# Shorter closing chain for the hyperbolic layer, and the residual read back pair by pair during the mean loop

A Trainium2 kernel in raw Bass, reviewed for correctness before it was run.

## The reference

~~~python
import numpy as np
import jax
import jax.numpy as jnp
def _softmax(x, axis=-1):
    return jax.nn.softmax(x, axis=axis)
def _gelu(x):
    return jax.nn.gelu(x, approximate=True)
def _silu(x):
    return jax.nn.silu(x)
def _sigmoid(x):
    return jax.nn.sigmoid(x)
def _layernorm(x, axis=-1, eps=1e-05):
    m = jnp.mean(x, axis=axis, keepdims=True)
    v = jnp.var(x, axis=axis, keepdims=True)
    return (x - m) / jnp.sqrt(v + eps)
def _scatter_add(tgt, idx, src, axis=0):
    return tgt.at[idx].add(src)
def _segment_sum(src, seg, n):
    return jax.ops.segment_sum(src, seg, n)
kernel_name = 'mk_adj_preln_d2_adj_r2_a82a8f'
def setup_inputs(seed: int=0):
    np.random.seed(seed)
    _w = jnp.asarray
    def _rec_inputs():
        import jax
        import jax.numpy as jnp
        _gk = jax.random.key(seed)
        x = -0.0005207 + 1.001 * jax.random.normal(jax.random.fold_in(_gk, 1), (4096, 256), jnp.float32)
        _a = jax.random.bernoulli(jax.random.fold_in(_gk, 2), 0.00390625, (4096, 4096))
        _a = jnp.logical_or(_a, jnp.swapaxes(_a, -1, -2))
        _a = jnp.logical_or(_a, jnp.eye(4096, dtype=bool))
        _af = _a.astype(jnp.float32)
        _af = _af * jax.random.uniform(jax.random.fold_in(_gk, 3), (4096, 4096), jnp.float32, 0.05, 5.41998)
        adj = _af
        return (x, adj)
    x, adj = _rec_inputs()
    def _L0_gnn_setup():
        import jax, jax.numpy as jnp
        import numpy as np
        N = 2048
        DIM_IN = 256
        DIM_Q = 256
        DIM_K = 256
        N_GRAPHS = 32
        key = jax.random.key(seed)
        ks = jax.random.split(key, 9)
        x = jax.random.normal(ks[0], (N, DIM_IN), dtype=jnp.float32)
        b = jax.random.normal(ks[1], (N, N), dtype=jnp.float32)
        edge_encoding = jax.random.normal(ks[2], (N, N), dtype=jnp.float32)
        ptr = jnp.arange(N_GRAPHS + 1, dtype=jnp.int64) * (N // N_GRAPHS)
        s_in = 1.0 / np.sqrt(DIM_IN)
        Wq = jax.random.normal(ks[3], (DIM_Q, DIM_IN), dtype=jnp.float32) * s_in
        bq = jnp.zeros((DIM_Q,), dtype=jnp.float32)
        Wk = jax.random.normal(ks[4], (DIM_K, DIM_IN), dtype=jnp.float32) * s_in
        bk = jnp.zeros((DIM_K,), dtype=jnp.float32)
        Wv = jax.random.normal(ks[5], (DIM_K, DIM_IN), dtype=jnp.float32) * s_in
        bv = jnp.zeros((DIM_K,), dtype=jnp.float32)
        return {'x': x, 'b': b, 'edge_encoding': edge_encoding, 'ptr': ptr, 'Wq': Wq, 'bq': bq, 'Wk': Wk, 'bk': bk, 'Wv': Wv, 'bv': bv}
    _L0_gnn_all = _L0_gnn_setup()
    _L0_gnn_in = {k: v for k, v in _L0_gnn_all.items() if k in ('ptr', 'Wq', 'bq', 'Wk', 'bk', 'Wv', 'bv')}
    del _L0_gnn_all
    def _L1_gnn_setup():
        import jax, jax.numpy as jnp
        import numpy as np
        KAPPA = -1.0
        EPS = 1e-10
        N, D_IN, D_OUT = (4096, 256, 256)
        def _artan_k(x):
            sc = np.sqrt(-KAPPA)
            return jnp.arctanh(jnp.clip(sc * x, -1.0 + 1e-07, 1.0 - 1e-07)) / sc
        def _tan_k(x):
            sc = np.sqrt(-KAPPA)
            return jnp.tanh(sc * x) / sc
        def _clamp_abs(x, eps=EPS):
            return jnp.where(x >= 0, 1.0, -1.0) * jnp.maximum(jnp.abs(x), eps)
        def _norm(x):
            return jnp.sqrt(jnp.maximum(jnp.sum(x * x, axis=-1, keepdims=True), EPS * EPS))
        def mobius_matvec(W, x):
            x_norm = _norm(x)
            mx = x @ W
            mx_norm = _norm(mx)
            res = _tan_k(mx_norm / x_norm * _artan_k(x_norm)) * (mx / mx_norm)
            return jnp.where(mx_norm <= EPS, 0.0, res)
        def mobius_scalar_mul(r, x):
            x_norm = _norm(x)
            return _tan_k(r * _artan_k(x_norm)) * (x / x_norm)
        def weighted_midpoint_lincomb(A, X):
            gamma = jnp.maximum(2.0 / (1.0 + KAPPA * jnp.sum(X * X, axis=-1, keepdims=True)), 1e-15)
            denom = _clamp_abs(A @ (gamma - 1.0))
            nom = A @ (gamma * X)
            two_mean = nom / denom
            sq = jnp.sum(two_mean * two_mean, axis=-1, keepdims=True)
            a_mean = two_mean / (1.0 + jnp.sqrt(jnp.maximum(1.0 + KAPPA * sq, EPS)))
            alpha = jnp.sum(A, axis=-1, keepdims=True)
            return mobius_scalar_mul(alpha, a_mean)
        def logmap0(x):
            xn = _norm(x)
            return _artan_k(xn) * x / xn
        def expmap0(u):
            un = _norm(u)
            return _tan_k(un) * u / un
        key = jax.random.key(seed)
        k1, k2, k3 = jax.random.split(key, 3)
        X = jax.random.normal(k1, (N, D_IN), dtype=jnp.float32) * 0.001
        A_hat = jax.random.uniform(k2, (N, N), dtype=jnp.float32) / N
        W = jax.random.normal(k3, (D_IN, D_OUT), dtype=jnp.float32) * 0.01
        return {'X': X, 'A_hat': A_hat, 'W': W}
    _L1_gnn_all = _L1_gnn_setup()
    _L1_gnn_in = {k: v for k, v in _L1_gnn_all.items() if k in ('W',)}
    del _L1_gnn_all
    return {'x': x, 'adj': adj, 'L0_gnn_ptr': _L0_gnn_in['ptr'], 'L0_gnn_Wq': _L0_gnn_in['Wq'], 'L0_gnn_bq': _L0_gnn_in['bq'], 'L0_gnn_Wk': _L0_gnn_in['Wk'], 'L0_gnn_bk': _L0_gnn_in['bk'], 'L0_gnn_Wv': _L0_gnn_in['Wv'], 'L0_gnn_bv': _L0_gnn_in['bv'], 'L1_gnn_W': _L1_gnn_in['W']}
def reference(x, adj, L0_gnn_ptr, L0_gnn_Wq, L0_gnn_bq, L0_gnn_Wk, L0_gnn_bk, L0_gnn_Wv, L0_gnn_bv, L1_gnn_W):
    import jax
    import jax.numpy as jnp
    def _L0_gnn_ref(x, b, edge_encoding, ptr, Wq, bq, Wk, bk, Wv, bv):
        import jax, jax.numpy as jnp
        import numpy as np
        N = 2048
        DIM_IN = 256
        DIM_Q = 256
        DIM_K = 256
        N_GRAPHS = 32
        n = x.shape[0]
        graph_id = jnp.searchsorted(ptr, jnp.arange(n), side='right') - 1
        mask = graph_id[:, None] == graph_id[None, :]
        query = x @ Wq.T + bq
        key = x @ Wk.T + bk
        value = x @ Wv.T + bv
        scale = 1.0 / jnp.sqrt(jnp.float32(query.shape[-1]))
        a = jnp.where(mask, query @ key.T * scale, 0.0)
        scores = (a + b + edge_encoding) * jnp.where(mask, 1.0, -1000000.0)
        softmax = jax.nn.softmax(scores, axis=-1) * mask
        return softmax @ value
    def _L1_gnn_ref(X, A_hat, W):
        import jax, jax.numpy as jnp
        import numpy as np
        KAPPA = -1.0
        EPS = 1e-10
        N, D_IN, D_OUT = (4096, 256, 256)
        def _artan_k(x):
            sc = np.sqrt(-KAPPA)
            return jnp.arctanh(jnp.clip(sc * x, -1.0 + 1e-07, 1.0 - 1e-07)) / sc
        def _tan_k(x):
            sc = np.sqrt(-KAPPA)
            return jnp.tanh(sc * x) / sc
        def _clamp_abs(x, eps=EPS):
            return jnp.where(x >= 0, 1.0, -1.0) * jnp.maximum(jnp.abs(x), eps)
        def _norm(x):
            return jnp.sqrt(jnp.maximum(jnp.sum(x * x, axis=-1, keepdims=True), EPS * EPS))
        def mobius_matvec(W, x):
            x_norm = _norm(x)
            mx = x @ W
            mx_norm = _norm(mx)
            res = _tan_k(mx_norm / x_norm * _artan_k(x_norm)) * (mx / mx_norm)
            return jnp.where(mx_norm <= EPS, 0.0, res)
        def mobius_scalar_mul(r, x):
            x_norm = _norm(x)
            return _tan_k(r * _artan_k(x_norm)) * (x / x_norm)
        def weighted_midpoint_lincomb(A, X):
            gamma = jnp.maximum(2.0 / (1.0 + KAPPA * jnp.sum(X * X, axis=-1, keepdims=True)), 1e-15)
            denom = _clamp_abs(A @ (gamma - 1.0))
            nom = A @ (gamma * X)
            two_mean = nom / denom
            sq = jnp.sum(two_mean * two_mean, axis=-1, keepdims=True)
            a_mean = two_mean / (1.0 + jnp.sqrt(jnp.maximum(1.0 + KAPPA * sq, EPS)))
            alpha = jnp.sum(A, axis=-1, keepdims=True)
            return mobius_scalar_mul(alpha, a_mean)
        def logmap0(x):
            xn = _norm(x)
            return _artan_k(xn) * x / xn
        def expmap0(u):
            un = _norm(u)
            return _tan_k(un) * u / un
        XW = mobius_matvec(W, X)
        AXW = weighted_midpoint_lincomb(A_hat, XW)
        return expmap0(jax.nn.relu(logmap0(AXW)))
    h = jnp.maximum(_layernorm(x, axis=-1), 0.0)
    x = x + _L0_gnn_ref(h, adj, adj, L0_gnn_ptr, L0_gnn_Wq, L0_gnn_bq, L0_gnn_Wk, L0_gnn_bk, L0_gnn_Wv, L0_gnn_bv)
    h = jnp.maximum(_layernorm(x, axis=-1), 0.0)
    x = x + _L1_gnn_ref(h, adj, L1_gnn_W)
    return x
_drawn_inputs = setup_inputs
def setup_inputs(seed=0):
    import zlib
    import numpy as np
    out = dict(_drawn_inputs(seed))
    spreads = {'L0_gnn_bq': (0.0, 0.8), 'L0_gnn_bk': (0.0, 0.8), 'L0_gnn_bv': (0.0, 0.1)}
    factors = {}
    for name, (base, spread) in spreads.items():
        noise = np.random.default_rng([zlib.crc32(name.encode()), seed]).standard_normal(out[name].shape)
        drawn = base * np.exp(spread * noise) if base else spread * noise
        out[name] = jnp.asarray(drawn.astype(out[name].dtype))
    for name, factor in factors.items():
        out[name] = (out[name] * factor).astype(out[name].dtype)
    return out
~~~

## The kernel before

This version passed the check below.

Parts that the change does not touch are left out, as marked.

~~~python
import concourse.bass as bass
from concourse import mybir
from contextlib import ExitStack
from dataclasses import dataclass
F32 = mybir.dt.float32
BF16 = mybir.dt.bfloat16
F32R = mybir.dt.float32r
I32 = mybir.dt.int32
ALU = mybir.AluOpType
ACT = mybir.ActivationFunctionType
AX = mybir.AxisListType
P = 128
LN_EPS = 1e-5
FAR = -1.0e6
EPS = 1e-10
CLIP = 1.0 - 1e-7
TINY_ARG = 0.25
PUSHED_OUT = 1.0e30
UPPER_BANK = (5, 0)
POINT_FUNCTIONS = [(ACT.Sqrt, "squares", "roots"), (ACT.Ln, 5, 5), (ACT.Tanh, 3, 3)]
FINISH_FUNCTIONS = [(ACT.Sqrt, "squares", "roots"), (ACT.Ln, 5, 5), (ACT.Tanh, 2, 2), (ACT.Ln, 5, 5),
                    (ACT.Tanh, 1, 3)]
FINISH_CHUNKS = (1, 2, 4, 5, 7)
FIRST_BATCH = 24
@dataclass
class Step:
    n: object
    m: object
    par: int
    mp: int
    def plus(self, d):
        over = (self.par + d) // 2
        return Step(self.n + d, self.m + over, (self.par + d) % 2, (self.mp + over) % 2)
    def tile(self, half):
        return self.m + half * self.par
def step_at(n):
    return Step(n, n // 2, n % 2, (n // 2) % 2)
def graph_layers_kernel(nc, x, adj, ptr, Wq, bq, Wk, bk, Wv, bv, W, out):
    N, D = x.shape
    T = N // P
    HT = T // 2
    KD = D // P
    CH = 512
    BPC = CH // P
    NG = N // CH
    HALF = N // 2
    HC = HALF // CH
    NPTR = ptr.shape[0]
    QD = 4
    RB = P // QD
    QC = N // QD
    NQ = 4
    CC = QC // NQ
    KB = CC // RB
    PAIRS = HT // 2
    EARLY = PAIRS - 2
    XW = D + 2
    HALFWAY = HT // 2
    FIRST_CHUNKS = [(t, q) for q in range(NQ) for t in range(2)]
    HALF_SCALE = 0.5 / float(D) ** 0.5
    x_g = x.rearrange("(g j p) d -> g p j d", p=P, j=BPC)
    x_halves = x.rearrange("(h s p) d -> s p h d", p=P, h=2)
    adj_t = adj.rearrange("(t p) n -> t p n", p=P)
    adj_q = adj.rearrange("(t s r) (a f) -> t s a r f", s=QD, r=RB, a=QD)
    out_g = out.rearrange("(g j p) d -> g p j d", p=P, j=BPC)
    ctx = ExitStack()
    with ctx:
        def sb(name, shape, dt=F32):
            return ctx.enter_context(nc.sbuf_tensor(name, shape, dt))
        def sem(name):
            return ctx.enter_context(nc.semaphore(name))
        x1_dram = nc.dram_tensor("x1_scratch", [N, XW], F32, kind="Internal").ap()
        x1_halves = x1_dram.rearrange("(h s p) d -> s p h d", p=P, h=2)
        x1_norms = x1_dram.rearrange("(a m u c) d -> a m c u d", a=QD, m=PAIRS, u=QD)
        w1 = sb("w1", [P, KD, D])
        bqk = sb("bqk", [P, 2, KD])
        junk = sb("junk", [P, 4, D], BF16)
        ident = sb("ident", [P, P])
        ident_b = sb("ident_b", [P, P], BF16)
        ones_b = sb("ones_b", [P, P], BF16)
        graph_col = sb("graph_col", [P, T])
        row_no = sb("row_no", [P, T])
        row_no_i = sb("row_no_i", [P, T], I32)
        ptr_i = sb("ptr_i", [P, NPTR], I32)
        ptr_f = sb("ptr_f", [P, NPTR])
        in_upper = sb("in_upper", [P, NPTR])
        below_end = sb("below_end", [P, NPTR])
        borders = sb("borders", [P, HT])
        border_hit = sb("border_hit", [P, HT])
        checks = sb("checks", [P, 4])
        fast = sb("fast", [P, 1], I32)
# ... lines 92 to 105 left out
        mean_sq = sb("mean_sq", [P, 3, T])
        roots = sb("roots", [P, 3, T])
        alpha = sb("alpha", [P, T])
        v = [sb(f"v{i}", [P, T]) for i in range(9)]
        rec = sb("rec", [P, T])
# ... lines 111 to 160 left out
        hT_hi = place("hT_hi", [P, 2, KD, CH], "scores", 0, F32R)
        hT_lo = place("hT_lo", [P, 2, KD, CH], "scores", 2 * KD * CH * 4, F32R)
        wT_hi = place("wT_hi", [P, 3, KD, D], "adjL", N * 4 + 2 * BPC * D * 4, F32R)
        wT_lo = place("wT_lo", [P, 3, KD, D], "small", 0, F32R)
        adjL = place("adjL", [P, 2, N], "adjL")
        adjU = place("adjU", [P, N], "adjU")
        scores = place("scores", [P, 2, HALF], "scores")
        mask_c = place("mask_c", [P, CH], "scores")
        factor_c = place("factor_c", [P, CH], "scores", CH * 4)
        near_c = place("near_c", [P, CH], "scores", 2 * CH * 4)
        X_hi = place("X_hi", [P, T, XW], "keys", 0, F32R)
        X_lo = place("X_lo", [P, T, XW], "keys", T * XW * 4, F32R)
        adjT_hi = [place(f"adjT_hi{i}", [P, KB, P], "scores", i * KB * P * 4, F32R) for i in range(4)]
        adjT_lo = [place(f"adjT_lo{i}", [P, KB, P], "keys", 2 * T * XW * 4 + i * KB * P * 4, F32R) for i in range(3)]
        adjT_lo.append(place("adjT_lo3", [P, KB, P], "graph", 0, F32R))
        res = place("res", [P, T, XW], "adjU")
        turned_2 = place("turned_2", [P, KB * P], "small", 47 * P * 4)
        x1_all = place("x1_all", [P, T, D], "qx")
        qx_v = qx[:, :, :].rearrange("p (g j) c -> p g j c", j=BPC)
        quarters = lambda a: a.rearrange("p (u m) -> p u m", u=QD)
        EARLY_COLS = (slice(None), slice(None), slice(0, EARLY))
        LAST_COLS = (slice(None), slice(None), slice(EARLY, PAIRS))
        msq_slots = quarters(point_sq[:, 2])
        qx_slots = qx[:, :, :].rearrange("p (u m) c -> p u m c", u=QD)
        norms_slots = norms_in[:, :, :].rearrange("p (u m) w -> p u m w", u=QD)
        val_v = values[:, :, :].rearrange("p (g j) d -> p g j d", j=BPC)
        keysL_t = keysL[:, :, :].rearrange("p k (t c) -> p k t c", c=P)
        graph_t = graph_row[:, :].rearrange("p (t c) -> p t c", c=P)
        adjL_t = adjL[:, :, :].rearrange("p a (t c) -> p a t c", c=P)
        adjL_q = adjL[:, :, :].rearrange("p a (s f) -> p a s f", s=QD)
        def psum(name, banks):
            return ctx.enter_context(nc.psum_tensor(name, [P, banks * CH], F32))
        bank0, bank12, bank34, bank5, bank67 = (
            psum(name, n) for name, n in (("bank0", 1), ("bank12", 2), ("bank34", 2), ("bank5", 1), ("bank67", 2)))
        bank = [bank0[:, :], bank12[:, 0:CH], bank12[:, CH:2 * CH], bank34[:, 0:CH], bank34[:, CH:2 * CH],
                bank5[:, :], bank67[:, 0:CH], bank67[:, CH:2 * CH]]
        turned = [bank12[:, :], bank34[:, :], turned_2[:, :], bank67[:, :]]
# ... lines 198 to 257 left out
        g_mask = sem("general_exp_masked")
        s_f = sem("factor_step")
        s_fa = sem("factor_function")
        s_msq = sem("squares_of_pair_kept")
# ... lines 262 to 273 left out
        d_scaled = sem("mean_scaled")
        s_x1_all = sem("x1_back")
        s_out_first = sem("first_out_groups_ready")
        s_out = sem("last_out_groups_ready")
# ... lines 278 to 311 left out
        def _(sp):
# ... lines 313 to 329 left out
            def x_pair(s):
                wait(sp, s_x1, 2 * s.n - 2)
                sp.dma_start(xt[:, s.par], x_halves[s.tile(HALFWAY)]).then_inc(s_xt[s.par], 16)
            def x1_store(s):
                sp.wait_ge(s_csq, s.n + 1)
                sp.dma_start(x1_halves[s.tile(HALFWAY)], x1[:, :, :]).then_inc(s_x1_out, 16)
# ... lines 336 to 347 left out
            with sp.If(flag > 0):
# ... lines 349 to 352 left out
                def step(s):
                    nxt = s.plus(1)
                    if not is_step(s, HT - 1):
                        sp.wait_ge(s_qk_used, (HC + 1) * s.n + HC)
                        sp.dma_start(adjU[:, HALF:N], adj_t[nxt.tile(HALFWAY) + HT][:, HALF:N]).then_inc(s_window, 16)
                        wait(sp, s_expL, s.n)
                        sp.dma_start(adjL[:, nxt.par], adj_t[nxt.tile(HALFWAY)]).then_inc(s_adjL[nxt.par], 16)
# ... lines 360 to 362 left out
                    if not is_step(s, HT - 1):
                        sp.wait_ge(s_expB, s.n + 1)
                        sp.sem_inc(s_sync_seen, 1)
                        sp.dma_start(adjU[:, 0:HALF], adj_t[nxt.tile(HALFWAY) + HT][:, 0:HALF]).then_inc(s_beside, 16)
# ... lines 367 to 377 left out
            with sp.Else():
                sp.wait_ge(s_v_ps, 2 * NG)
                def pair(s):
                    x_pair(s)
                    for slot in range(2):
                        wait(sp, s_pT_ps, (2 * s.n + slot) * NG)
                        sp.dma_start(adjL[:, 0], adj_t[s.tile(HALFWAY) + HT * slot]).then_inc(g_adj, 16)
                    x1_store(s)
                steps(sp, pair)
                for m in range(PAIRS):
                    norms_back(m, HT)
                sp.wait_ge(s_mx, HT)
                mean_adj(0, 0)
                mean_adj(1, 1)
            def mean_adj_next(t, par):
                sp.wait_ge(d_turned, place_of(t, NQ - 1) + 1)
                mean_adj(t + 2, par)
            sp.wait_ge(s_x1_out, 16 * HT)
            sp.wait_ge(s_lo, T)
            for t in range(2):
                mean_adj_next(t, t)
                for part in range(2 * t, 2 * t + 2):
                    sp.dma_start(x1_all[:, part * HT // 2:(part + 1) * HT // 2, :],
                                 x1_dram[part * N // 4:(part + 1) * N // 4, 0:D].rearrange("(t p) d -> p t d", p=P))\
                      .then_inc(s_x1_all, 16)
            with sp.Fori(1, HT - 1) as i:
                for par in range(2):
                    mean_adj_next(2 * i + par, par)
            for g in range(NG):
                if g * BPC < FIRST_BATCH:
                    sp.wait_ge(s_out_first, g + 1)
                else:
                    sp.wait_ge(s_out, g + 1 - FIRST_BATCH // BPC)
                sp.dma_start(out_g[g], res[:, g * BPC:(g + 1) * BPC, 0:D]).then_inc(s_stored, 16)
            sp.wait_ge(s_stored, 16 * NG)
        @block.gpsimd
        def _(pool):
            pool.iota(row_no_i[:, :], pattern=[[P, T]], base=0, channel_multiplier=1).then_inc(s_rows, 1)
            pool.memset(ident[:, :], 0.0).then_inc(s_ident, 1)
            pool.memset(ones_b[:, :], 1.0).then_inc(s_ident, 1)
            pool.wait_ge(s_ident, 2)
            pool.affine_select(out=ident[:, :], in_=ident[:, :], compare_op=ALU.not_equal, fill=1.0, base=0,
                               pattern=[[-1, P]], channel_multiplier=1).then_inc(s_ident, 1)
            pool.wait_ge(s_kq, 2 * KD * NG // 2 + KD)
            pool.wait_ge(s_fast, 1)
            flag = pool.value_load(fast[0:1, 0:1], min_val=0, max_val=1)
            def stage(t):
                always(pool)
                pool.tensor_copy(q_hi[:, :, :].rearrange("p k c -> p (k c)"), qx[:, t, 0:D])
                pool.drain()
                pool.tensor_tensor(q_lo[:, :, :].rearrange("p k c -> p (k c)"), qx[:, t, 0:D],
                                   q_hi[:, :, :].rearrange("p k c -> p (k c)").bitcast(F32), ALU.subtract)\
                    .then_inc(s_q, 1)
            def stage_low(t):
                always(pool)
                pool.tensor_copy(q_low[:, :, :].rearrange("p k c -> p (k c)"), qx[:, t, 0:D]).then_inc(s_q, 1)
            with pool.If(flag > 0):
                def stage_pair(s):
                    wait(pool, s_qk, (HC + 1) * s.n)
                    stage(s.tile(HALFWAY) + HT)
                    stage_low(s.tile(HALFWAY))
                def step(s):
                    if not is_step(s, HT - 1):
                        stage_pair(s.plus(1))
                    pool.wait_ge(s_own, s.n + 1)
                    always(pool)
                    pool.tensor_tensor(own[:, s.par, :], own[:, s.par, :], same[:, s.par, :], ALU.mult)\
                        .then_inc(s_own_m, 1)
                stage_pair(step_at(0))
                pool.wait_ge(s_kq, 2 * KD * NG)
                steps(pool, step)
            with pool.Else():
                def pair(s):
                    for slot in range(2):
                        wait(pool, g_qk, NG * (2 * s.n + slot))
                        stage(s.tile(HALFWAY) + HT * slot)
                        stage_low(s.tile(HALFWAY) + HT * slot)
                steps(pool, pair)
            pool.wait_ge(s_x1_all, 16 * 4)
            for t in range(FIRST_BATCH):
                pool.wait_ge(d_scaled, t + 1)
                last = pool.tensor_tensor(res[:, t, 0:D], res[:, t, 0:D], x1_all[:, t, :], ALU.add)
                if t % BPC == BPC - 1:
                    last.then_inc(s_out_first, 1)
        @block.tensor
        def _(pe):
            pe.wait_ge(s_ident, 3)
            pe.wait_ge(s_w, 16 * 3)
            for n in range(3):
                for h in range(KD):
                    for k in range(KD):
                        last = pe.transpose(bank[2 + n][:, k * D + h * P:k * D + (h + 1) * P],
                                            w_raw[:, n, h, k * P:(k + 1) * P], ident[:, :])
                last.then_inc(s_wt_ps, 1)
            def graph_numbers(g):
                pe.wait_ge(s_diag, g + 1)
                pe.wait_ge(s_kq, 4 * g + 1)
# ... lines 475 to 489 left out
            hT_parts, wT_parts = (hT_hi, hT_lo), (wT_hi, wT_lo)
            every = slice(None)
            def project(g, par):
                pe.wait_ge(s_hT, KD * (g + 1))
# ... lines 494 to 548 left out
            with pe.If(flag > 0):
                def scores_of(s):
                    pe.wait_ge(s_q, 2 * s.n + 2)
                    for c in range(HC + 1):
                        b = 1 + (s.par * (HC + 1) + c) % 2
                        wait(pe, s_qk_used, (HC + 1) * s.n + c - 1)
                        for k in range(KD):
# ... lines 556 to 558 left out
                            else:
                                last = pe.matmul(bank[b][:, 0:P], q_low[:, k, :], keysL_t[:, k, s.tile(HALFWAY), :],
# ... lines 561 to 576 left out
                def weigh(s, c):
# ... lines 578 to 586 left out
                    else:
                        wait(pe, s_x1, 2 * s.n)
                        last = pe.matmul(bank[6][:, 0:D], probT[:, b, 0, :], values[:, s.tile(HALFWAY), :], start=True,
# ... lines 590 to 675 left out
        def _(act):
            def deviation(g):
                act.wait_ge(s_var, g + 1)
                act.activation(rstd[:, :], mv[:, :, 1], ACT.Sqrt, bias=ln_eps[:, 0:1]).then_inc(s_std, 1)
            def relu_h(g, par):
                act.wait_ge(s_hT_ps, g + 1)
# ... lines 682 to 741 left out
            def asked():
                done[0] += 1
                act.wait_ge(s_f, done[0])
            def point_function(n, cols):
                asked()
                fn, src, dst = POINT_FUNCTIONS[n]
                if src == "squares":
                    for a in range(3):
                        last = act.activation(quarters(roots[:, a])[cols], quarters(point_sq[:, a])[cols], fn)
                    last.then_inc(s_fa, 1)
                else:
# ... lines 753 to 823 left out
            with act.Else():
# ... lines 825 to 850 left out
                points_high(3)
            def function(fn, src, dst, squares, cols):
                asked()
                if src == "squares":
                    act.activation(roots[:, :, cols], squares[:, :, cols], fn).then_inc(s_fa, 1)
                else:
                    act.activation(v[dst][:, cols], v[src][:, cols], fn).then_inc(s_fa, 1)
# ... lines 858 to 909 left out
            for fn, src, dst in FINISH_FUNCTIONS:
                function(fn, src, dst, mean_sq, slice(FIRST_BATCH, T))
        @block.vector
        def _(dve):
# ... lines 914 to 929 left out
            def low_h(g, par):
                for k in range(KD):
                    dve.wait_ge(s_hT_hi, KD * g + k + 1)
                    dve.scalar_tensor_tensor(out=hT_lo[:, par, k, :], in0=bank[k][:, :], scalar=0.0,
                                             in1=hT_hi[:, par, k, :].bitcast(F32), op0=ALU.max,
                                             op1=ALU.subtract).then_inc(s_hT, 1)
            dve.memset(ln_eps[:, :], LN_EPS)
# ... lines 937 to 952 left out
            dve.wait_ge(s_small, 16 * 5)
            dve.tensor_scalar(bqk[:, 0], bqk[:, 0], HALF_SCALE, None, ALU.mult).then_inc(s_const, 1)
            statistics(1, 1)
            normalise(1, 1)
# ... lines 957 to 963 left out
            dve.tensor_tensor(border_eq[:, :, :], borders[:, :].unsqueeze(2).to_broadcast([P, HT, NPTR]),
                              ptr_f[:, :].unsqueeze(1).to_broadcast([P, HT, NPTR]), ALU.is_equal)
            dve.tensor_scalar(in_upper[:, :], ptr_f[:, :], float(HALF), None, ALU.is_gt)
            dve.tensor_scalar(below_end[:, :], ptr_f[:, :], float(N), None, ALU.is_lt)
            dve.drain()
            dve.tensor_reduce(border_hit[:, :], border_eq[:, :, :], AX.X, ALU.max)
            dve.tensor_tensor(in_upper[:, :], in_upper[:, :], below_end[:, :], ALU.mult)
            dve.drain()
# ... lines 972 to 975 left out
            dve.drain()
            dve.tensor_scalar(fast[:, :], checks[:, 2:3], float(HT), None, ALU.is_ge).then_inc(s_fast, 1)
            def diagonal(g):
                wait(dve, s_grow_ps, g - 1)
                for j in range(BPC):
                    t = g * BPC + j
                    last = dve.tensor_scalar(diag[:, g % 2, j * P:(j + 1) * P], ident_b[:, :],
                                             graph_col[:, t:t + 1], None, ALU.mult)
                last.then_inc(s_diag, 1)
            def project(g, par):
# ... lines 986 to 1011 left out
            def centre(s):
# ... lines 1013 to 1022 left out
                for slot in range(2):
                    dve.tensor_scalar(cent[:, slot], x1[:, slot, 0:D], mv1[:, slot, 0:1], 0.0, ALU.subtract, ALU.max)\
                       .then_inc(s_cent, 1)
            taken = [0]
            def function_done():
                taken[0] += 1
                dve.wait_ge(s_fa, taken[0])
            def ts(o, a, s1, s2, op0, op1=ALU.bypass):
                last = dve.tensor_scalar(o, a, s1, s2, op0, op1) if s2 is not None else dve.tensor_scalar(o, a, s1, None, op0)
                return last
            def tt(o, a, b, op):
                return dve.tensor_tensor(o, a, b, op)
            def artanh_start(a, t1, t2):
                ts(t1, a, -1.0, 1.0, ALU.mult, ALU.add)
                ts(t2, a, 1.0, None, ALU.add)
                dve.drain()
                dve.reciprocal(t1, t1)
                dve.drain()
                tt(t1, t1, t2, ALU.mult).then_inc(s_f, 1)
            def artanh_series(a, t2, t3):
                tt(t2, a, a, ALU.mult)
                dve.drain()
                ts(t3, t2, 1.0 / 13, None, ALU.mult)
                for c in (11, 9, 7, 5, 3):
                    dve.drain()
                    dve.scalar_tensor_tensor(out=t3, in0=t3, scalar=1.0 / c, in1=t2, op0=ALU.add, op1=ALU.mult)
                dve.drain()
                dve.scalar_tensor_tensor(out=t3, in0=t3, scalar=1.0, in1=a, op0=ALU.add, op1=ALU.mult)
                ts(t2, a, TINY_ARG, None, ALU.is_lt)
            def artanh_end(o, t1, t2, t3):
                function_done()
                dve.scalar_tensor_tensor(out=t3, in0=t1, scalar=-0.5, in1=t3, op0=ALU.mult, op1=ALU.add)
                dve.drain()
                tt(t3, t3, t2, ALU.mult)
                dve.drain()
                dve.scalar_tensor_tensor(out=o, in0=t1, scalar=0.5, in1=t3, op0=ALU.mult, op1=ALU.add)
                dve.drain()
            V = [a[:, :] for a in v]
            Vh = [quarters(a[:, :]) for a in v]
            def points_root(c, products, back, loads):
                dve.wait_ge(back, 16 * loads)
                dve.wait_ge(s_msq, products)
                dve.tensor_copy(quarters(point_sq[:, 1])[c], norms_slots[..., 1][c])
                ts(quarters(point_sq[:, 0])[c], norms_slots[..., 0][c], LN_EPS, None, ALU.add).then_inc(s_f, 1)
            def points_norms(c):
                v0, v1, v2, v3, v4, v5, v6 = (a[c] for a in Vh[0:7])
                function_done()
                dve.reciprocal(v0, quarters(roots[:, 0])[c])
                dve.drain()
                tt(v1, v0, quarters(roots[:, 1])[c], ALU.mult)
                tt(v4, v0, quarters(roots[:, 2])[c], ALU.mult)
                dve.drain()
                ts(v3, v1, EPS, CLIP, ALU.max, ALU.min)
                ts(v1, v1, EPS, None, ALU.max)
                ts(v2, v4, EPS, None, ALU.max)
                ts(v4, v4, EPS, None, ALU.is_gt)
                dve.drain()
                artanh_start(v3, v5, v6)
            def points_series(c):
                v0, v1, v2, v3, v4, v5, v6, v7 = (a[c] for a in Vh[0:8])
                dve.drain()
                artanh_series(v3, v6, v7)
                dve.reciprocal(v1, v1)
                tt(v4, v4, v0, ALU.mult)
                dve.drain()
                tt(v1, v1, v2, ALU.mult)
                dve.reciprocal(v0, v2)
                dve.drain()
                tt(v4, v4, v0, ALU.mult)
            def points_scaled(c):
                v1, v3, v5, v6, v7 = (Vh[i][c] for i in (1, 3, 5, 6, 7))
                artanh_end(v3, v5, v6, v7)
                tt(v3, v3, v1, ALU.mult).then_inc(s_f, 1)
            def points_factor(c):
                v3, v4, v8 = (Vh[i][c] for i in (3, 4, 8))
                dve.drain()
                function_done()
                tt(v3, v3, v4, ALU.mult)
                dve.drain()
                tt(v4, v3, v3, ALU.mult)
                dve.drain()
                tt(v4, v4, quarters(point_sq[:, 2])[c], ALU.mult)
                dve.drain()
                ts(v4, v4, -1.0, 1.0, ALU.mult, ALU.add)
                dve.drain()
                dve.reciprocal(v4, v4)
                dve.drain()
                ts(v4, v4, 2.0, 1e-15, ALU.mult, ALU.max)
                dve.drain()
                tt(v8, v3, v4, ALU.mult).then_inc(s_f, 1)
            def points_edge(c):
                v4, v5, v6, v7 = (Vh[i][c] for i in (4, 5, 6, 7))
                ts(v5, v4, -1.0, None, ALU.add)
                dve.memset(v6, 1.0)
                dve.memset(v7, 0.0)
# ... lines 1118 to 1121 left out
                dve.drain()
                tt(quarters(X_lo[:, :, D])[c], v5, quarters(X_hi[:, :, D])[c].bitcast(F32), ALU.subtract)\
                    .then_inc(s_edge, 1)
            POINT_PARTS = (points_norms, points_series, points_scaled, points_factor, points_edge)
# ... lines 1126 to 1132 left out
            def points_early():
                points_root(EARLY_COLS, 2 * EARLY, s_norms, QD * EARLY)
                for part in POINT_PARTS:
                    part(EARLY_COLS)
            def adj_turn(t, par, q, n):
                arrived = 16 * QD * (t // 2 + 1) if isinstance(t, int) else 8 * QD * t - 8 * QD * par + 16 * QD
# ... lines 1139 to 1153 left out
            with dve.If(flag > 0):
                def scores_upper(s):
                    dve.wait_ge(s_window, 16 * s.n + 16)
                    wait(dve, s_pT_ps, (HC + 1) * (s.n - 2) + HC)
                    for c in range(HC):
                        dve.wait_ge(s_qk, (HC + 1) * s.n + c + 1)
                        dve.sem_inc(s_seen, 1)
                        dve.tensor_tensor_reduce(out=scores[:, s.par, c * CH:(c + 1) * CH],
                                                 in0=adjU[:, HALF + c * CH:HALF + (c + 1) * CH],
                                                 in1=bank[1 + (s.par * (HC + 1) + c) % 2][:, :], scale=1.0,
                                                 scalar=-3.0e38, op0=ALU.add, op1=ALU.max,
                                                 accum_out=mx[:, c:c + 1]).then_inc(s_qk_used, 1)
                def scores_lower(s):
                    low = s.tile(HALFWAY)
                    wait(dve, s_own_m, s.n - 1)
                    dve.tensor_scalar(same[:, s.par, :], graph_t[:, low, :], graph_col[:, bass.ds(low, 1)], None, ALU.is_equal)
                    dve.drain()
                    dve.tensor_scalar(factor[:, :], same[:, s.par, :], 1.0 - FAR, FAR, ALU.mult, ALU.add)
# ... lines 1172 to 1174 left out
                def maximum(par, slot, done):
                    dve.drain()
                    dve.scalar_tensor_tensor(out=top[:, :], in0=least[:, :], scalar=FAR, in1=top[:, :],
                                             op0=ALU.mult, op1=ALU.max)
                    dve.drain()
                    dve.tensor_scalar(neg_top[:, par, slot:slot + 1], top[:, :], -2.0, None, ALU.mult).then_inc(done, 1)
                def maximum_upper(s):
                    dve.wait_ge(s_beside, 16 * s.n + 16)
                    dve.tensor_reduce(least[:, :], adjU[:, 0:HALF], AX.X, ALU.min)
                    dve.tensor_reduce(top[:, :], mx[:, 0:HC], AX.X, ALU.max)
                    maximum(s.par, 1, s_maxU)
                def maximum_lower(s):
                    low = s.tile(HALFWAY)
# ... lines 1188 to 1194 left out
                    dve.tensor_tensor_reduce(out=own[:, s.par, :], in0=far_part[:, :], in1=near_part[:, :], scale=1.0,
                                             scalar=-3.0e38, op0=ALU.add, op1=ALU.max, accum_out=top[:, :])
                    dve.tensor_reduce(least[:, :], adjL[:, s.par], AX.X, ALU.min)
                    maximum(s.par, 0, s_maxL)
                def sums(s):
# ... lines 1200 to 1229 left out
            with dve.Else():
                def pair(s):
                    for slot in range(2):
                        n = 2 * s.n + slot
                        dve.wait_ge(g_adj, 16 * n + 16)
                        for c in range(NG):
                            cols = slice(c * CH, (c + 1) * CH)
                            dve.tensor_scalar(mask_c[:, :], graph_row[:, cols],
                                              graph_col[:, bass.ds(s.tile(HALFWAY) + HT * slot, 1)], None, ALU.is_equal)
# ... lines 1239 to 1245 left out
                            dve.tensor_tensor_reduce(out=adjL[:, 0, cols], in0=adjL[:, 0, cols], in1=near_c[:, :], scale=1.0,
                                                     scalar=-3.0e38, op0=ALU.add, op1=ALU.max, accum_out=mx[:, c:c + 1])
                            dve.drain()
                        dve.tensor_reduce(top[:, :], mx[:, 0:NG], AX.X, ALU.max)
                        dve.drain()
                        dve.tensor_scalar(neg_top[:, s.par, slot:slot + 1], top[:, :], -2.0, None, ALU.mult).then_inc(g_max, 1)
                        dve.wait_ge(g_exp, n + 1)
                        for c in range(NG):
                            cols = slice(c * CH, (c + 1) * CH)
                            dve.tensor_scalar(mask_c[:, :], graph_row[:, cols],
                                              graph_col[:, bass.ds(s.tile(HALFWAY) + HT * slot, 1)], None, ALU.is_equal)
# ... lines 1257 to 1297 left out
            adj_low(7)
            def finish_root(c):
                ts(mean_sq[:, 0, c], mean_sq[:, 1, c], -1.0, 1.0, ALU.mult, ALU.add)
                dve.drain()
                ts(mean_sq[:, 0, c], mean_sq[:, 0, c], EPS, None, ALU.max).then_inc(s_f, 1)
            def finish_mean(c):
                function_done()
                ts(V[0][:, c], roots[:, 0, c], 1.0, None, ALU.add)
                dve.drain()
                dve.reciprocal(V[0][:, c], V[0][:, c])
                dve.drain()
                tt(V[1][:, c], V[0][:, c], roots[:, 1, c], ALU.mult)
                dve.drain()
                ts(V[2][:, c], V[1][:, c], EPS, CLIP, ALU.max, ALU.min)
                ts(V[1][:, c], V[1][:, c], EPS, None, ALU.max)
                dve.drain()
                artanh_start(V[2][:, c], V[5][:, c], V[6][:, c])
            def finish_series(c):
                dve.drain()
                artanh_series(V[2][:, c], V[6][:, c], V[7][:, c])
                dve.reciprocal(V[1][:, c], V[1][:, c])
                dve.drain()
                tt(V[0][:, c], V[0][:, c], V[1][:, c], ALU.mult)
            def finish_scaled(c):
                artanh_end(V[2][:, c], V[5][:, c], V[6][:, c], V[7][:, c])
                tt(V[2][:, c], V[2][:, c], alpha[:, c], ALU.mult).then_inc(s_f, 1)
            def finish_product(c):
                function_done()
                tt(V[0][:, c], V[0][:, c], V[2][:, c], ALU.mult)
                dve.drain()
                tt(V[1][:, c], V[0][:, c], roots[:, 1, c], ALU.mult)
                dve.drain()
                ts(V[2][:, c], V[1][:, c], EPS, CLIP, ALU.max, ALU.min)
                ts(V[1][:, c], V[1][:, c], EPS, None, ALU.max)
                dve.drain()
                artanh_start(V[2][:, c], V[5][:, c], V[6][:, c])
            def finish_log(c):
                artanh_end(V[2][:, c], V[5][:, c], V[6][:, c], V[7][:, c])
                tt(V[0][:, c], V[0][:, c], V[2][:, c], ALU.mult)
                dve.drain()
                tt(V[1][:, c], V[0][:, c], roots[:, 2, c], ALU.mult)
                dve.drain()
                ts(V[1][:, c], V[1][:, c], EPS, None, ALU.max).then_inc(s_f, 1)
            def finish_exp(c):
                dve.drain()
                dve.reciprocal(V[2][:, c], V[1][:, c])
                dve.drain()
                tt(V[0][:, c], V[0][:, c], V[2][:, c], ALU.mult)
                dve.drain()
                function_done()
                tt(V[0][:, c], V[0][:, c], V[3][:, c], ALU.mult)
            FINISH_PARTS = (finish_root, finish_mean, finish_series, finish_scaled, finish_product, finish_series,
                            finish_log, finish_exp)
            def add_layer(t):
                last = dve.scalar_tensor_tensor(out=res[:, t, 0:D], in0=res[:, t, 0:D], scalar=v[0][:, t:t + 1],
                                                in1=x1_all[:, t, :], op0=ALU.mult, op1=ALU.add)
                if t % BPC == BPC - 1:
                    last.then_inc(s_out, 1)
            def mean_scales(t, tiles, ready):
                cols = bass.ds(t, tiles)
                dve.wait_ge(d_nom, ready)
                ts(sgn[:, 0:tiles], res[:, cols, D:D + 2], 0.0, 2.0, ALU.is_ge, ALU.mult)
                dve.drain()
                ts(sgn[:, 0:tiles], sgn[:, 0:tiles], -1.0, None, ALU.add)
                dve.drain()
                tt(size[:, 0:tiles], res[:, cols, D:D + 2], sgn[:, 0:tiles], ALU.mult)
                dve.drain()
                ts(rec[:, cols], size[:, 0:tiles, 0], EPS, None, ALU.max)
                tt(turn[:, cols], sgn[:, 0:tiles, 0], sgn[:, 0:tiles, 1], ALU.mult)
                dve.tensor_copy(alpha[:, cols], size[:, 0:tiles, 1])
                dve.drain()
                dve.reciprocal(rec[:, cols], rec[:, cols])
                dve.drain()
                tt(turn[:, cols], turn[:, cols], rec[:, cols], ALU.mult).then_inc(d_r, tiles)
            def mean_tile(t, par):
                if is_step(t, T - 4):
                    dve.wait_ge(d_sq, 1)
                for q in range(NQ):
                    if q < NQ - 1:
                        adj_turn(t, par, q + 1, NQ * t + q + 1)
                    elif not is_step(t, T - 1):
                        adj_turn(t + 1, 1 - par, 0, NQ * t + NQ)
                    adj_low(NQ * t + q, q)
                    n = NQ * (t - T + 4) + q if after(t, T - 5) and isinstance(t, int) else -1
                    if 0 <= n < len(FINISH_PARTS):
                        FINISH_PARTS[n](slice(0, FIRST_BATCH))
                    if n == len(FINISH_PARTS) - 1:
                        dve.drain().then_inc(d_v0, 1)
                    if q == 0 and par == 1:
                        mean_scales(t - 3, 2, t - 1)
            mean_tiles(dve, mean_tile)
            mean_scales(T - 2, 1, T - 1)
            mean_scales(T - 1, 1, T)
            dve.wait_ge(s_x1_all, 16 * 4)
            dve.wait_ge(d_sq, 2)
            for part in FINISH_PARTS:
                part(slice(FIRST_BATCH, T))
            dve.drain()
            for t in range(FIRST_BATCH, T):
                add_layer(t)
_INS = ["x", "adj", "L0_gnn_ptr", "L0_gnn_Wq", "L0_gnn_bq", "L0_gnn_Wk", "L0_gnn_bk", "L0_gnn_Wv", "L0_gnn_bv",
        "L1_gnn_W"]
def kernel(**inputs):
    import numpy as _np
    import concourse.bacc as _bacc
    from concourse import mybir as _mybir
    from concourse.bass_utils import run_bass_kernel_spmd as _run
    nc = _bacc.Bacc("TRN2", target_bir_lowering=False, num_devices=1, dynamic_dma_scratch_size=1024)
    arrays, args = {}, []
    for name in _INS:
        a = _np.ascontiguousarray(inputs[name])
        arrays[f"in_{name}"] = a
        args.append(nc.dram_tensor(f"in_{name}", a.shape, _mybir.dt.from_np(a.dtype), kind="ExternalInput").ap())
    shape = inputs["x"].shape
    args.append(nc.dram_tensor("out_x", shape, _mybir.dt.float32, kind="ExternalOutput").ap())
# ... lines 1413 to 1416 left out
~~~

## The change

The closing scalar chain of the second layer drops a tanh that the next step undoes with an artanh. With a unit direction, `artanh(clip(tanh(r)))` is `min(r, artanh(CLIP))`, so a single min against `FURTHEST` replaces one Tanh, one Ln and three vector stages. The read-back of the residual `x1` into `x1_all` is cut from four large loads at the start of the mean loop into sixteen two-tile loads, one per trip, so that it competes less with the adjacency loads. GpSimd starts on the first 24 tiles once their twelve loads have arrived, and VectorE waits for all sixteen before the last tiles.

~~~diff
--- before.py
+++ after.py
@@ -1,4 +1,5 @@
+import math
 import concourse.bass as bass
 from concourse import mybir
 from contextlib import ExitStack
 from dataclasses import dataclass
@@ -13,15 +14,15 @@
 LN_EPS = 1e-5
 FAR = -1.0e6
 EPS = 1e-10
 CLIP = 1.0 - 1e-7
+FURTHEST = math.atanh(1.0 - 2.0 ** -23)
 TINY_ARG = 0.25
 PUSHED_OUT = 1.0e30
 UPPER_BANK = (5, 0)
 POINT_FUNCTIONS = [(ACT.Sqrt, "squares", "roots"), (ACT.Ln, 5, 5), (ACT.Tanh, 3, 3)]
-FINISH_FUNCTIONS = [(ACT.Sqrt, "squares", "roots"), (ACT.Ln, 5, 5), (ACT.Tanh, 2, 2), (ACT.Ln, 5, 5),
-                    (ACT.Tanh, 1, 3)]
-FINISH_CHUNKS = (1, 2, 4, 5, 7)
+FINISH_FUNCTIONS = [(ACT.Sqrt, "squares", "roots"), (ACT.Ln, 5, 5), (ACT.Tanh, 1, 3)]
+FINISH_CHUNKS = (1, 2, 4)
 FIRST_BATCH = 24
 @dataclass
 class Step:
     n: object
@@ -69,8 +70,9 @@
             return ctx.enter_context(nc.sbuf_tensor(name, shape, dt))
         def sem(name):
             return ctx.enter_context(nc.semaphore(name))
         x1_dram = nc.dram_tensor("x1_scratch", [N, XW], F32, kind="Internal").ap()
+        x1_pairs = x1_dram.rearrange("(i j p) d -> i p j d", j=2, p=P)[:, :, :, 0:D]
         x1_halves = x1_dram.rearrange("(h s p) d -> s p h d", p=P, h=2)
         x1_norms = x1_dram.rearrange("(a m u c) d -> a m c u d", a=QD, m=PAIRS, u=QD)
         w1 = sb("w1", [P, KD, D])
         bqk = sb("bqk", [P, 2, KD])
@@ -175,8 +177,9 @@
         adjT_lo.append(place("adjT_lo3", [P, KB, P], "graph", 0, F32R))
         res = place("res", [P, T, XW], "adjU")
         turned_2 = place("turned_2", [P, KB * P], "small", 47 * P * 4)
         x1_all = place("x1_all", [P, T, D], "qx")
+        x1_all_2 = x1_all[:, :, :].rearrange("p (i j) d -> p i j d", j=2)
         qx_v = qx[:, :, :].rearrange("p (g j) c -> p g j c", j=BPC)
         quarters = lambda a: a.rearrange("p (u m) -> p u m", u=QD)
         EARLY_COLS = (slice(None), slice(None), slice(0, EARLY))
         LAST_COLS = (slice(None), slice(None), slice(EARLY, PAIRS))
@@ -395,15 +398,16 @@
             sp.wait_ge(s_x1_out, 16 * HT)
             sp.wait_ge(s_lo, T)
             for t in range(2):
                 mean_adj_next(t, t)
-                for part in range(2 * t, 2 * t + 2):
-                    sp.dma_start(x1_all[:, part * HT // 2:(part + 1) * HT // 2, :],
-                                 x1_dram[part * N // 4:(part + 1) * N // 4, 0:D].rearrange("(t p) d -> p t d", p=P))\
-                      .then_inc(s_x1_all, 16)
+            def x1_back(i):
+                sp.dma_start(x1_all_2[:, i], x1_pairs[i]).then_inc(s_x1_all, 16)
             with sp.Fori(1, HT - 1) as i:
                 for par in range(2):
                     mean_adj_next(2 * i + par, par)
+                x1_back(i - 1)
+            for i in range(HT - 2, HT):
+                x1_back(i)
             for g in range(NG):
                 if g * BPC < FIRST_BATCH:
                     sp.wait_ge(s_out_first, g + 1)
                 else:
@@ -452,9 +456,9 @@
                         wait(pool, g_qk, NG * (2 * s.n + slot))
                         stage(s.tile(HALFWAY) + HT * slot)
                         stage_low(s.tile(HALFWAY) + HT * slot)
                 steps(pool, pair)
-            pool.wait_ge(s_x1_all, 16 * 4)
+            pool.wait_ge(s_x1_all, 16 * FIRST_BATCH // 2)
             for t in range(FIRST_BATCH):
                 pool.wait_ge(d_scaled, t + 1)
                 last = pool.tensor_tensor(res[:, t, 0:D], res[:, t, 0:D], x1_all[:, t, :], ALU.add)
                 if t % BPC == BPC - 1:
@@ -1319,22 +1323,12 @@
                 dve.drain()
                 tt(V[0][:, c], V[0][:, c], V[1][:, c], ALU.mult)
             def finish_scaled(c):
                 artanh_end(V[2][:, c], V[5][:, c], V[6][:, c], V[7][:, c])
-                tt(V[2][:, c], V[2][:, c], alpha[:, c], ALU.mult).then_inc(s_f, 1)
-            def finish_product(c):
-                function_done()
-                tt(V[0][:, c], V[0][:, c], V[2][:, c], ALU.mult)
-                dve.drain()
-                tt(V[1][:, c], V[0][:, c], roots[:, 1, c], ALU.mult)
-                dve.drain()
-                ts(V[2][:, c], V[1][:, c], EPS, CLIP, ALU.max, ALU.min)
-                ts(V[1][:, c], V[1][:, c], EPS, None, ALU.max)
-                dve.drain()
-                artanh_start(V[2][:, c], V[5][:, c], V[6][:, c])
-            def finish_log(c):
-                artanh_end(V[2][:, c], V[5][:, c], V[6][:, c], V[7][:, c])
-                tt(V[0][:, c], V[0][:, c], V[2][:, c], ALU.mult)
+                tt(V[2][:, c], V[2][:, c], alpha[:, c], ALU.mult)
+                dve.drain()
+                dve.scalar_tensor_tensor(out=V[0][:, c], in0=V[2][:, c], scalar=FURTHEST, in1=V[0][:, c], op0=ALU.min,
+                                         op1=ALU.mult)
                 dve.drain()
                 tt(V[1][:, c], V[0][:, c], roots[:, 2, c], ALU.mult)
                 dve.drain()
                 ts(V[1][:, c], V[1][:, c], EPS, None, ALU.max).then_inc(s_f, 1)
@@ -1345,10 +1339,9 @@
                 tt(V[0][:, c], V[0][:, c], V[2][:, c], ALU.mult)
                 dve.drain()
                 function_done()
                 tt(V[0][:, c], V[0][:, c], V[3][:, c], ALU.mult)
-            FINISH_PARTS = (finish_root, finish_mean, finish_series, finish_scaled, finish_product, finish_series,
-                            finish_log, finish_exp)
+            FINISH_PARTS = (finish_root, finish_mean, finish_series, finish_scaled, finish_exp)
             def add_layer(t):
                 last = dve.scalar_tensor_tensor(out=res[:, t, 0:D], in0=res[:, t, 0:D], scalar=v[0][:, t:t + 1],
                                                 in1=x1_all[:, t, :], op0=ALU.mult, op1=ALU.add)
                 if t % BPC == BPC - 1:
@@ -1387,9 +1380,9 @@
                         mean_scales(t - 3, 2, t - 1)
             mean_tiles(dve, mean_tile)
             mean_scales(T - 2, 1, T - 1)
             mean_scales(T - 1, 1, T)
-            dve.wait_ge(s_x1_all, 16 * 4)
+            dve.wait_ge(s_x1_all, 16 * HT)
             dve.wait_ge(d_sq, 2)
             for part in FINISH_PARTS:
                 part(slice(FIRST_BATCH, T))
             dve.drain()
~~~

## The check

The check is the build for the chip, then a run in the instruction-level simulator with its race detector on. The run must end, and the outputs must be finite and agree with the reference within bounds. The ways it can end:

A. it passes
B. a data race: two accesses to the same memory (SBUF, PSUM or DRAM) that nothing orders, a PSUM bank conflict among them
C. a semaphore race: a wait that different increments can meet, or an increment or clear that is not ordered with a wait and can change what the wait sees
D. deadlock or hang: instructions wait on each other for ever, whether the build finds the cycle, the simulator stops, or the run times out
E. NaN or inf turns up in an output or on the way
F. wrong values: finite, but they differ from the reference by more than the check allows
G. a read of memory that was never written or still holds another tile's data, or an access out of bounds
H. the build refuses the kernel: no space, an operand or instruction that the hardware rules do not allow, or a check of the builder such as low-precision accumulation
I. the chip stops the program with an error

## The review, before the run

**Closing arithmetic.** After `finish_series`, V[0] is 1/(1+root) divided by the norm of a, so V[0]·roots1 is 1. The old product, clip, artanh and division therefore reduce to V[0]·min(r, artanh(CLIP)).
- In fp32, 1 − 1e-7 rounds to 1 − 2^-23, which is the argument of `FURTHEST` (about 8.318).
- r is non-negative, because `alpha` is copied from `size`, a value times its own sign.
- Rounding near saturation is damped by the final tanh. Values look safe.

**Function handshakes.** `s_f` rises three times per batch: in `finish_root`, in `artanh_start` inside `finish_mean`, and at the end of `finish_scaled`. `function_done` runs three times: in `finish_mean`, `artanh_end` and `finish_exp`. `FINISH_FUNCTIONS` has three entries.
- Chunks (1, 2, 4) keep the former pairing. The DVE part at n=4 waits for the Tanh that ACT issues at chunk 4, as `finish_product` did.
- `d_v0` now rises at n=4 instead of n=7, which is earlier and cannot starve a waiter.

**Hazards on v.** Every new dependent vector instruction has a `dve.drain()` before it. ACT reads V[1] and writes V[3], while DVE in `finish_exp` only reads V[1] and writes V[2] and V[0] until `function_done()`. Safe.

**Load shapes and coverage.** `x1_pairs[i]` is [128, 2, 256], and `x1_all_2[:, i]` matches it.
- The loop runs i = 1..14 and loads pairs 0..13; the tail loads 14 and 15. Each of the 16 pairs is loaded once.
- The source is complete after `sp.wait_ge(s_x1_out, 16 * HT)`. The destination over `qx` is written later than before. Safe.
- A register index on the SBUF side of a DMA is a small build risk.

**Semaphore s_x1_all.** This place deserves the least trust. All sixteen loads increment one semaphore, to 16·16 = 256.
- DVE waits `16 * HT` = 256. That is the total, so only all loads together can meet it. Sound.
- GpSimd waits `16 * FIRST_BATCH // 2` = 192, then reads tiles 0..23, which are pairs 0..11.
- The value 192 means those twelve loads only if pairs 12..15 cannot have contributed. `x1_back` waits for nothing on `s_x1_all`. Between pair 11 and pair 12 SP waits only on `d_turned`, which concerns adjacency turns and says nothing about the completion of pair 11.
- SP waits for nothing that GpSimd reports after its wait until the output loop, so pair 12 may be issued before GpSimd passes.

The Trainium skill's page "DMA: Bandwidth & Descriptors" says that DMAs of one issuing engine do not complete in FIFO order. It also says that loads in flight on a shared semaphore can fill each other's count. With eleven loads landed (176), eight engines of pair 11 and eight of pair 12 also give 192, while half of tiles 22 and 23 is stale.

In simulated time the loads are far apart, so the values would come out right. A race detector judges ordering, and here different increments can meet the wait.

The earlier code never relied on this. GpSimd waited `16 * 4`, the total, although three of the four parts already covered 24 tiles. Concurrent loads elsewhere use a semaphore per slot (`s_xt[s.par]`, `s_adjL[nxt.par]`), and `points_root` takes its semaphore as an argument. A second semaphore for pairs 12..15, with GpSimd waiting on the full total of the first, would close the gap.

**Deadlock.** `x1_back` adds no wait to SP, and all loads that GpSimd and DVE need are issued before the output loop. No cycle.

Chances: A 30%, B 9%, C 52%, D 3%, E 1%, F 2%, G 1%, H 2%, I 0%.

Forecast: C.

## The result

The version failed with a semaphore race.

~~~text
SemaphoreRace: SP (I-923) increments semaphore 180:x1_back from 192 to 208 and is not ordered after Pool (I-1459)'s wait for it >= 192, which can be met by SP (I-923) (incremented it to 16), SP (I-923) (incremented it to 32), SP (I-923) (incremented it to 48), SP (I-923) (incremented it to 64), SP (I-923) (incremented it to 80), SP (I-923) (incremented it to 96), SP (I-923) (incremented it to 112), SP (I-923) (incremented it to 128), SP (I-923) (incremented it to 144), SP (I-923) (incremented it to 160), SP (I-923) (incremented it to 176), SP (I-923) (incremented it to 192) and also by SP (I-923) (incremented it to 32), SP (I-923) (incremented it to 48), SP (I-923) (incremented it to 64), SP (I-923) (incremented it to 80), SP (I-923) (incremented it to 96), SP (I-923) (incremented it to 112), SP (I-923) (incremented it to 128), SP (I-923) (incremented it to 144), SP (I-923) (incremented it to 160), SP (I-923) (incremented it to 176), SP (I-923) (incremented it to 192) and this update: on hardware the wait may pass after either.
~~~

## The repair

A later version passed the same check. Against the failing version:

~~~diff
--- before.py
+++ after.py
@@ -391,28 +391,27 @@
                     norms_back(m, HT)
                 sp.wait_ge(s_mx, HT)
                 mean_adj(0, 0)
                 mean_adj(1, 1)
             def mean_adj_next(t, par):
                 sp.wait_ge(d_turned, place_of(t, NQ - 1) + 1)
                 mean_adj(t + 2, par)
             sp.wait_ge(s_x1_out, 16 * HT)
             sp.wait_ge(s_lo, T)
+            def x1_back(i):
+                sp.dma_start(x1_all_2[:, i], x1_pairs[i]).then_inc(s_x1_all, 16)
             for t in range(2):
                 mean_adj_next(t, t)
-            def x1_back(i):
-                sp.dma_start(x1_all_2[:, i], x1_pairs[i]).then_inc(s_x1_all, 16)
+                x1_back(t)
             with sp.Fori(1, HT - 1) as i:
                 for par in range(2):
                     mean_adj_next(2 * i + par, par)
-                x1_back(i - 1)
-            for i in range(HT - 2, HT):
-                x1_back(i)
+                x1_back(i + 1)
             for g in range(NG):
                 if g * BPC < FIRST_BATCH:
                     sp.wait_ge(s_out_first, g + 1)
                 else:
                     sp.wait_ge(s_out, g + 1 - FIRST_BATCH // BPC)
                 sp.dma_start(out_g[g], res[:, g * BPC:(g + 1) * BPC, 0:D]).then_inc(s_stored, 16)
             sp.wait_ge(s_stored, 16 * NG)
         @block.gpsimd
         def _(pool):
@@ -451,19 +450,19 @@
                 pool.wait_ge(s_kq, 2 * KD * NG)
                 steps(pool, step)
             with pool.Else():
                 def pair(s):
                     for slot in range(2):
                         wait(pool, g_qk, NG * (2 * s.n + slot))
                         stage(s.tile(HALFWAY) + HT * slot)
                         stage_low(s.tile(HALFWAY) + HT * slot)
                 steps(pool, pair)
-            pool.wait_ge(s_x1_all, 16 * FIRST_BATCH // 2)
+            pool.wait_ge(s_x1_all, 16 * HT)
             for t in range(FIRST_BATCH):
                 pool.wait_ge(d_scaled, t + 1)
                 last = pool.tensor_tensor(res[:, t, 0:D], res[:, t, 0:D], x1_all[:, t, :], ALU.add)
                 if t % BPC == BPC - 1:
                     last.then_inc(s_out_first, 1)
         @block.tensor
         def _(pe):
             pe.wait_ge(s_ident, 3)
             pe.wait_ge(s_w, 16 * 3)
~~~

## Which parts matter

Each of these was run through the same check:

- only the part of the repair at lines 400 to 403 (from `for t in range(2):`) of the failing version: failed with a data race ("RaceCondition: Single-core race (core 0) / WRITE(x1_all_97) without proper synchronization with prior op WRITE(x1_all_97) that updates x1_back to 16, but this WRITE only waited on x1_back >= 0. Both are SDMA packets (numbered per (queue, engine) ring, over the whole run, in the order their producers registered them): prior is packets on HWDGE queue of SP (qSPDynamicHW) engines 0,1,2,3,4,5,6,7,8,9,10,11,12,13,14,15 (#141 on engine 0); current is packets on HWDGE queue of SP (qSPDynamicHW) engines 0,1,2,3,4,5,6,7,8,9,10,11,12,13,14,15 (#155 on engine 0): s")
- only the part of the repair at lines 407 to 409 (from `x1_back(i - 1)`) of the failing version: failed with a semaphore race, as before
- only the part of the repair at lines 460 to 460 (from `pool.wait_ge(s_x1_all, 16 * FIRST_BATCH // 2)`) of the failing version: passed the check

## Why

**The fault.** The change splits the read-back of `x1` into sixteen loads. All of them use `sp.dma_start(x1_all_2[:, i], x1_pairs[i]).then_inc(s_x1_all, 16)`. GpSimd does not wait for their total. It waits part of the way up:

`pool.wait_ge(s_x1_all, 16 * FIRST_BATCH // 2)`

With `FIRST_BATCH = 24` this is 192, the count of twelve loads. The code takes 192 to mean pairs 0 to 11, which hold tiles 0 to 23. Nothing makes it mean that.

**How the message arises.** `sp.Fori(1, HT - 1)` with HT = 16 runs i = 1 to 14, and each trip issues `x1_back(i - 1)`. The thirteenth increment, from 192 to 208, is therefore trip i = 13, pair 12. This is the update the tool names.

Between pair 11's load and this one, the printed code has SP wait only in `mean_adj_next`, on `d_turned`; the body of `mean_adj` is left out. The message shows that nothing orders this load after GpSimd's wait. Pair 12 may therefore raise the semaphore before GpSimd has passed.

The tool prints two sets of twelve updates that reach 192. One is the first twelve loads. The other leaves out the first load and takes pair 12 instead. In the second case GpSimd passes without the increment of pair 0, tiles 0 and 1.

**Why the old code passed.** GpSimd waited `16 * 4`, the total of four loads. A wait for the total can be met in one way only. VectorE's new `dve.wait_ge(s_x1_all, 16 * HT)` is 256, also the total, and is sound.

**What removes it.** `pool.wait_ge(s_x1_all, 16 * HT)` in place of the 192 wait. That line alone passed the check. It is a cure and not a silencing: 256 is reached only when all sixteen loads have finished, and these include pairs 0 to 11. The price is that GpSimd also waits for four loads its batch does not read.

**What has nothing to do with it.** The rest of the repair moves the loads two pairs earlier. Pairs 0 and 1 follow the first two `mean_adj_next` calls, the loop issues `x1_back(i + 1)`, and the tail after the loop goes. Neither half of that move helps by itself:
- With only the part at lines 400 to 403, the loop still starts at pair 0. Pairs 0 and 1 are loaded twice, and the check reports two writes of `x1_all` that nothing orders. This is an effect of applying half a move.
- With only the part at lines 407 to 409, the 192 wait remains and so does the semaphore race. That half also leaves pairs 0 and 1 unloaded, and its fourteen loads raise the semaphore only to 224, short of VectorE's 256.

Together the two halves again load each pair once. Issuing the last load earlier may shorten GpSimd's longer wait, but no run above measures that.

**Not settled.** The check stopped at this race, but the run with only the GpSimd line changed keeps the new closing arithmetic and passes. A second semaphore for pairs 12 to 15 would also separate the counts; not run.

## On a chip

Harm is possible but not shown. The Trainium skill's page "DMA: Bandwidth & Descriptors" reports stale data on trn2 when two loads in flight shared one semaphore and the later one filled the earlier one's count, and the same count could let GpSimd add old bytes from an `x1_all` tile that has not landed here. In this kernel the first fourteen loads are a loop trip apart (the last two follow pair 13 directly), so one of pairs 0 to 11 would have to lag behind pair 12 or a later load, and nothing shown gives the time a load or a trip takes.

## The review in hindsight

The review was right. The deciding step was to set the 192 wait against the 256 total and ask whether pairs 12 to 15 could contribute before GpSimd passed. It then found that SP waits only on `d_turned` between loads. Comparing the new wait with the earlier `16 * 4`, a wait for the total, confirmed that the change had introduced a new kind of wait.

Its worked case was narrower than the fault. It let pair 11 lag and mixed half of its increments with half of pair 12's. The tool's alternative set instead lacks the first load entirely, since none of the loads is ordered after another's completion. Any of tiles 0 to 23 may be the stale ones, not just 22 and 23.

Its suggested second semaphore was not run; a smaller change, raising GpSimd's wait to the total in one line, passed.

## What to carry to other kernels

When a few large DMAs become many small ones on one semaphore, recompute every wait and compare it with the total number of increments. A wait for the total can be met in one way only. For a wait below the total on DMA loads, check that every later increment is ordered after that wait, or after the completion of all the loads it is meant to count; issue order on one engine does not supply this, because DMAs need not complete in that order. Otherwise wait for the total, as the passing run did, or follow the skill's rule of one semaphore per in-flight slot.
